# A change to a kernel

A Trainium2 kernel in raw Bass. Each change is traced through the code before it is run; then its result is given, and at the end why.

## The inputs

The reference program's inputs, by name, type and shape:

~~~text
L0_attn_x: float32 [8, 512, 128]
L0_attn_Wa_w: float32 [32, 128]
L0_attn_Wa_b: float32 [32]
L0_attn_log_gamma: float32 []
L0_attn_WB_w: float32 [32, 128]
L0_attn_WB_b: float32 [32]
L0_attn_WC_w: float32 [128, 32]
L0_attn_WC_b: float32 [128]
L0_attn_D_skip: float32 [128]
L0_attn_ln_w: float32 [128]
L0_attn_ln_b: float32 [128]
L0_ffn_norm_scale: float32 [128]
L0_ffn_gate_w: float32 [128, 8]
L0_ffn_gate_b: float32 [8]
L0_ffn_mlp1_w: float32 [8, 128, 512]
L0_ffn_mlp1_b: float32 [8, 512]
L0_ffn_mlp2_w: float32 [8, 256, 128]
L0_ffn_mlp2_b: float32 [8, 128]
~~~

## The kernel

This version passes the check below. Parts that the changes do not touch are left out, as marked.

~~~python
from contextlib import ExitStack
import numpy as np
import concourse.bass as bass
from concourse import mybir
ALU = mybir.AluOpType
ACT = mybir.ActivationFunctionType
AX = mybir.AxisListType
F32 = mybir.dt.float32
F32R = mybir.dt.float32r
I32 = mybir.dt.int32
P = 128
B, T, D = 8, 512, 128
NS = 32
BG = 4
NG = B // BG
TT = T // P
NU = NG * TT
UT = BG * P
NE = 8
HB = 2
L = 8
C1 = T // L
C2 = C1 // L
KB = NS // 2 - 1
EPS = 1e-5
# ... lines 26 to 28 left out
def shape_constants():
    dft = np.zeros((P, 2, NG, P))
    idft = np.zeros((P, 2, NG, P))
# ... lines 32 to 43 left out
    select = np.zeros((2 * NE, NE, P))
    for e in range(NE):
        select[e, e], select[e + NE, e] = 1.0, 1.0
    rank = np.tile(NE - np.arange(NE), (P, 1))
    return {"ident": np.eye(P), "dft": dft, "idft": idft, "select": select, "rank": rank}
def build(nc, x, wab, bab, log_gamma, wc4, rows2, cols3, gate_w, gate_b, w1, b1, w2, b2x2,
          ident, dft, idft, select, rank, out):
    with ExitStack() as ctx:
        def sb(name, shape, dt=F32):
            return ctx.enter_context(nc.sbuf_tensor(name, shape, dt))
        def sem(name):
            return ctx.enter_context(nc.semaphore(name))
# ... lines 56 to 64 stand in the diff
        rows_s = sb("rows_s", [P, 2, D])
        cols_s = sb("cols_s", [P, 3])
        gate_ws = sb("gate_ws", [P, NE])
        gate_bs = sb("gate_bs", [P, NE])
        rank_s = sb("rank_s", [P, NE])
        ident_s = sb("ident_s", [P, P])
# ... lines 71 to 138 stand in the diff
        half_set = sem("half_set")
        dve_chain = sem("dve_chain")
# ... lines 141 to 145 left out
        xn_done = sem("xn_done")
        proj_done = sem("proj_done")
        r0_done = sem("r0_done")
        skip_done = sem("skip_done")
        a_done = sem("a_done")
        u_done = sem("u_done")
        ahat_done = sem("ahat_done")
        uhat_done = sem("uhat_done")
# ... lines 154 to 158 left out
        ucol_done = sem("ucol_done")
        scan_done = sem("scan_done")
        ih_done = sem("ih_done")
        hT_done = sem("hT_done")
        y_done = sem("y_done")
        y_read = sem("y_read")
        y_stats = sem("y_stats")
        y_scales = sem("y_scales")
        yn_done = sem("yn_done")
        x1_done = sem("x1_done")
        x1_stats = sem("x1_stats")
        x1_scales = sem("x1_scales")
        t_done = sem("t_done")
        tTr_done = sem("tTr_done")
        tT_done = sem("tT_done")
        tT_split = sem("tT_split")
        r1_done = sem("r1_done")
# ... lines 176 to 178 left out
        whl_done = sem("whl_done")
        wTr_done = sem("wTr_done")
        wT_done = sem("wT_done")
        gl_ready = sem("gl_ready")
        w_ready = sem("w_ready")
        g_done = sem("g_done")
        l_done = sem("l_done")
# ... lines 186 to 191 stand in the diff
        tr_done = sem("tr_done")
        clip_done = sem("clip_done")
# ... lines 194 to 209 stand in the diff
        out_v = out.rearrange("(g i) (j p) d -> p g j i d", g=NG, p=P)
        @block.sync
        def _(sp):
            for b in range(B):
# ... lines 214 to 230 stand in the diff
            def link(ins):
                chain[0] += 1
                ins.then_inc(pool_chain, 1)
# ... lines 234 to 253 stand in the diff
                pool.wait_ge(r0_done, TT * (b + 1))
                link(pool.tensor_tensor(r, r, rows_s[:, 0:1, :].to_broadcast([P, TT, D]), ALU.mult))
                pool.tensor_tensor(r, r, rows_s[:, 1:2, :].to_broadcast([P, TT, D]),
                                   ALU.add).then_inc(skip_done, 1)
# ... lines 258 to 275 stand in the diff
                                       ALU.add).then_inc(x1_done, 1)
# ... lines 277 to 390 stand in the diff
                if h == 0 and not (first and e < 2):
# ... lines 392 to 421 stand in the diff
            def link(ins):
                chain[0] += 1
                ins.then_inc(dve_chain, 1)
                dve.wait_ge(dve_chain, chain[0])
            def loose(ins):
                chain[0] += 1
                ins.then_inc(dve_chain, 1)
                return chain[0]
            def stats(tiles, which, n, done):
                last = [loose(dve.bn_stats(st[:, n % 2, k, :], tl)) for k, tl in enumerate(tiles)]
                for k in range(BG):
# ... lines 433 to 444 stand in the diff
                if b >= 1:
                    a = b - 1
                    dve.wait_ge(x_scales, a + 1)
                    if a >= 2:
                        dve.wait_ge(zT_done, a - 1)
                    for j in range(TT):
# ... lines 451 to 464 stand in the diff
            dve.tensor_tensor(b2_lo[:], b2_s[:], b2_hi[:].bitcast(F32), ALU.subtract).then_inc(setup, 1)
            dve.wait_ge(sq_done, 2)
            dve.tensor_tensor(gt[:], sq[:, 0, :], sq[:, 1, :], ALU.add).then_inc(mag2_done, 1)
            dve.tensor_scalar(areal[:], areal[:], 1e-8, None, ALU.max).then_inc(guard_done, 1)
            dve.wait_ge(mag_done, 1)
            dve.tensor_scalar(gt[:], gt[:], 1e-8, None, ALU.max).then_inc(guard_done, 1)
# ... lines 471 to 480 left out
            dve.wait_ge(ucol_done, 2)
# ... lines 482 to 540 left out
            carry_level(v2[:, :, :, 1:], S3[:, :, 0:C2 - 1], L, C2 - 1)
            carry_level(S[:, :, :, 1:], S2[:, 0:2, 0:C1 - 1], L, C1 - 1)
            dve.tensor_copy(S[0:B, 0:2, :, :], hreal[:].rearrange("p r (c l) -> p r l c", l=L))\
               .then_inc(scan_done, 1)
            def y_in(n):
                dve.wait_ge(y_done, n + 1)
                dve.wait_ge(skip_done, BG * (n // TT + 1))
                dve.tensor_tensor(R[:, n, :, :], bank[:, Y_BANKS + n % 4, :].rearrange("p (i d) -> p i d", d=D),
# ... lines 549 to 558 stand in the diff
            def t_norm(n):
                dve.wait_ge(x1_scales, n + 1)
                dve.wait_ge(zT_done, B)
                if n >= 2:
                    dve.wait_ge(tTr_done, n - 1)
# ... lines 564 to 575 stand in the diff
            def bc8(v):
                return v.rearrange("p (t o) -> p t o", o=1).to_broadcast([P, NT, NE])
            def bct(v):
                return v.rearrange("p (o e) -> p o e", o=1).to_broadcast([P, NT, NE])
            link(dve.tensor_tensor(lg[:, 0, :, :],
                                   bank[:, LOGITS, 0:NT * NE].rearrange("p (t e) -> p t e", e=NE),
                                   bct(gate_bs[:]), ALU.add))
            for k in range(2):
# ... lines 584 to 588 left out
                if k == 0:
                    flat = "p t e -> p (t e)"
# ... lines 591 to 593 left out
            dve.tensor_tensor(m12[:, 2, :], m12[:, 0, :], m12[:, 1, :], ALU.subtract).then_inc(gap_done, 1)
            dve.tensor_tensor(m12[:, 3, :], m12[:, 1, :], m12[:, 0, :], ALU.subtract).then_inc(gap_done, 1)
# ... lines 596 to 600 left out
            dve.tensor_copy(whl[:, :, 0:NE], whi[:].bitcast(F32)).then_inc(whl_done, 1)
            dve.tensor_tensor(whl[:, :, NE:2 * NE], wtok[:], whi[:].bitcast(F32),
                              ALU.subtract).then_inc(whl_done, 1)
            def glu_half(s, e, h, reused):
# ... lines 605 to 607 left out
                dve.tensor_scalar(gact[:, e % 2, h, :], bank[:, 2 * h, :], b1_s[:, e, 0, h:h + 1],
                                  LIMIT, ALU.add, ALU.min).then_inc(g_done, 1)
            def clip(s, e):
                dve.wait_ge(l_done, s * 2 + 2)
                dve.tensor_scalar(lin[:, e % 2, :, :], lin[:, e % 2, :, :], LIMIT + 1.0, 1.0 - LIMIT,
                                  ALU.min, ALU.max).then_inc(clip_done, 1)
            def combine(s, e, reused):
# ... lines 615 to 627 stand in the diff
                dve.wait_ge(o_done, v + 1)
                for i in range(BG):
                    dve.bn_stats(st[:, 0, i, :], O[:, i, :]).then_inc(o_bn, 1)
            def out_aggregate(v):
# ... lines 632 to 647 stand in the diff
                    glu_half(s, e, 0, not (first and e < 2))
# ... lines 649 to 676 stand in the diff
                    if b >= 2:
                        pe.wait_ge(xn_done, b - 1)
                    turn_four(zT_bank(b), lambda i: Z[:, b % 2, i, :], zT_done)
# ... lines 680 to 703 stand in the diff
                    last = pe.matmul(bank[:, HT_BANK + g, :], idft_s[:, r, g, :],
                                     S[:, r, :, :].rearrange("p l c -> p (l c)"),
                                     start=(r == 0), stop=(r == 1))
                last.then_inc(ih_done, 1)
            def project(n):
                g, j = divmod(n, TT)
                pe.wait_ge(hT_done, g + 1)
                if n >= 4:
                    pe.wait_ge(y_read, n - 3)
                pe.matmul(bank[:, Y_BANKS + n % 4, :], hT[:, g, j * P:(j + 1) * P], wc4_s[:],
# ... lines 714 to 725 stand in the diff
                    last = pe.matmul(bank[:, LOGITS, t * NE:(t + 1) * NE], tT[:, n % 2, i * P:(i + 1) * P],
                                     gate_ws[:], start=True, stop=True)
                last.then_inc(logit_done, 1)
            for n in range(4):
                project(n)
            for n in range(NU + 1):
                if n + 4 < NU:
                    project(n + 4)
                if n < NU:
# ... lines 735 to 749 stand in the diff
            def mlp1_half(u, s, e, h, first):
                k = s * 2 + h
                if not (first and e == 0):
                    pe.wait_ge(g_done, k - 1)
                    pe.wait_ge(l_done, k - 1)
# ... lines 755 to 771 stand in the diff
                                         start=False, stop=False)
# ... lines 773 to 780 stand in the diff
                    s = u * NE + e
                    if not (first and e < 2):
                        pe.wait_ge(wb_done, s - 1)
# ... lines 784 to 803 stand in the diff
def kernel(**inputs):
    import concourse.bacc as bacc
    from concourse.bass_utils import run_bass_kernel_spmd
    a = {k.split("_", 2)[2]: np.asarray(v) for k, v in inputs.items()}
    f = a["x"].dtype
    wab = np.zeros((P, 2, BG, P), f)
    wc4 = np.zeros((P, BG * D), f)
# ... lines 811 to 814 left out
    arrays = {
        "x": a["x"],
        "wab": wab,
        "bab": np.stack([np.tile(a["Wa_b"], BG), np.tile(a["WB_b"], BG)], 1),
        "log_gamma": a["log_gamma"].reshape(1, 1),
        "wc4": wc4,
        "rows2": np.stack([a["D_skip"], a["WC_b"]]),
        "cols3": np.stack([a["ln_w"], a["ln_b"], a["norm_scale"]], 1),
        "gate_w": a["gate_w"],
# ... lines 824 to 830 stand in the diff
    order = ["x", "wab", "bab", "log_gamma", "wc4", "rows2", "cols3", "gate_w", "gate_b", "w1", "b1",
             "w2", "b2x2", "ident", "dft", "idft", "select", "rank"]
    nc = bacc.Bacc("TRN2", target_bir_lowering=False, num_devices=1)
    feeds, args = {}, []
    for name in order:
        arr = np.ascontiguousarray(arrays[name])
# ... lines 837 to 843 left out
~~~

## The check

Each version is built for the chip and then run in the instruction-level simulator with its race detector on. The run must end, and the outputs must be finite and agree with the reference within bounds. A version can fail by a data race, a semaphore race, a deadlock, NaN or inf, wrong values, a read of memory that it has not written, or a refusal by the build. The simulator fills memory that was never written with NaN and refuses most reads of bytes that still belong to an earlier tile.

## Change 1, to the kernel above

~~~diff
--- before.py
+++ after.py
@@ -56,9 +56,6 @@
         bank = ctx.enter_context(nc.psum_tensor("bank", [P, NBANK, 512], F32))
         X = sb("X", [P, NU, BG, D])
         R = sb("R", [P, NU, BG, D])
-        Z = sb("Z", [P, 2, BG, D])
-        xnT = sb("xnT", [P, 2, T])
-        wab_s = sb("wab_s", [P, 2, BG, P])
         bab_s = sb("bab_s", [P, 2])
         gam = sb("gam", [P, 2])
         wc4_s = sb("wc4_s", [P, BG * D])
@@ -71,68 +68,72 @@
         dft_s = sb("dft_s", [P, 2, NG, P])
         dftg = sb("dftg", [P, 2, NG, P])
         idft_s = sb("idft_s", [P, 2, NG, P])
-        w1_st = sb("w1_st", [P, 2, 2 * HB * P])
-        w1_hi = sb("w1_hi", [P, NE, 2, HB, P], F32R)
-        w1_lo = sb("w1_lo", [P, NE, 2, HB, P], F32R)
-        w2_s = sb("w2_s", [P, NE, HB, D])
+        w1_hi = sb("w1_hi", [P, NE, 2 * HB * P], F32R)
+        w1_lo = sb("w1_lo", [P, NE, 2 * HB * P], F32R)
+        w2_hi = sb("w2_hi", [P, NE, HB * D], F32R)
+        w2_lo = sb("w2_lo", [P, NE, HB * D], F32R)
         b1_s = sb("b1_s", [P, NE, 2, HB])
-        b2_s = sb("b2_s", [2 * NE, D])
         b2_hi = sb("b2_hi", [2 * NE, D], F32R)
         b2_lo = sb("b2_lo", [2 * NE, D], F32R)
         sel_r = sb("sel_r", [2 * NE, NE, P], F32R)
         st = sb("st", [P, 2, BG, 6])
         mv = sb("mv", [P, 3, B, BG, 2])
-        nrm = sb("nrm", [P, 3, B, 5, BG])
-        half = sb("half", [P, 8])
-        au = sb("au", [P, 2, NG, T])
-        areal = wab_s[0:B, :, :, :].rearrange("p r i m -> p r (i m)")
-        ureal = sb("ureal", [B, 2, T])
-        hreal = xnT[0:B, :, :]
-        acuc = sb("acuc", [P, 5, L, C1])
-        acol, ucol = acuc[:, 0:3, :, :], acuc[:, 3:5, :, :]
-        S = sb("S", [P, 4, L, C1])
+        nrm = sb("nrm", [P, 3, B, 6, BG])
+        half = sb("half", [P, 2 * BG])
         a2 = sb("a2", [P, 3, C1])
         S2 = sb("S2", [P, 4, C1])
         a3 = sb("a3", [P, 3, C2])
         S3 = sb("S3", [P, 2, C2])
-        pr = sb("pr", [P, 2, 2, L * C1])
-        sq, gt = pr[:, 0, :, :], pr[:, 1, 0, :]
-        hT = sb("hT", [P, NG, T])
-        sel_s = hT[0:2 * NE, :, :].rearrange("p a b -> p (a b)").rearrange("p (e m) -> p e m", m=P)
-        tT = sb("tT", [P, 2, UT])
         tT_hi = sb("tT_hi", [P, NU * UT], F32R)
         tT_lo = sb("tT_lo", [P, NU * UT], F32R)
+        pw_hi = sb("pw_hi", [P, 2, HB, UT], F32R)
+        pw_lo = sb("pw_lo", [P, 2, HB, UT], F32R)
         NT = NU * BG
-        TE = NT * NE
-        w1_flat = w1_st[:].rearrange("p a b -> p (a b)")
-        xn_flat = xnT[:].rearrange("p a b -> p (a b)")
-        def router_view(flat, k, *shape):
-            v = flat[:, k * TE:k * TE + int(np.prod(shape))]
-            names = "abc"[:len(shape)]
-            sizes = dict(zip(names, shape))
-            return v.rearrange(f"p ({' '.join(names)}) -> p {' '.join(names)}", **sizes)
-        lg = router_view(w1_flat, 0, 2, NT, NE)
-        oh = router_view(w1_flat, 2, 2, NT, NE)
-        eq = router_view(xn_flat, 0, NT, NE)
-        wtok = router_view(xn_flat, 1, NT, NE)
-        whl = router_view(xn_flat, 2, NT, 2 * NE)
         m12 = sb("m12", [P, 6, NT])
         whi = sb("whi", [P, NT, NE], F32R)
         wT = sb("wT", [2 * NE, NU * UT], F32R)
+        au = sb("au", [P, 2, NG, T])
+        pr = sb("pr", [P, 2, 2, L * C1])
+        acuc = sb("acuc", [P, 5, L, C1])
+        xnT = sb("xnT", [P, 2, T])
+        Z = sb("Z", [P, 2, BG, D])
+        tT = sb("tT", [P, 2, UT])
+        wab_s = sb("wab_s", [P, 2, BG, P])
+        def part(tensor, start, *shape):
+            names = "abcd"[:len(tensor.shape) - 1]
+            flat = tensor[:].rearrange(f"p {' '.join(names)} -> p ({' '.join(names)})")
+            names = "abcd"[:len(shape)]
+            return flat[:, start:start + int(np.prod(shape))].rearrange(
+                f"p ({' '.join(names)}) -> p {' '.join(names)}", **dict(zip(names, shape)))
+        w_st = part(pr, 0, 4, 512)
+        sel_s = part(tT, 0, NE, P)[0:2 * NE]
+        b2_s = part(S2, 0, D)[0:2 * NE]
+        acol, ucol = acuc[:, 0:3, :, :], acuc[:, 3:5, :, :]
+        sq, gt = pr[:, 0, :, :], pr[:, 1, 0, :]
+        S = part(au, 0, 4, L, C1)
+        areal = part(wab_s, 0, 2, T)[0:B]
+        ureal = part(Z, 0, 2, T)[0:B]
+        hreal = xnT[0:B, :, :]
+        hT = part(acuc, 0, NG, T)
+        TE = NT * NE
+        lg = part(pr, 0, 2, NT, NE)
+        oh = part(pr, 2 * TE, 2, NT, NE)
+        eq = part(xnT, 0, NT, NE)
+        wtok = part(xnT, TE, NT, NE)
+        whl = part(xnT, 2 * TE, NT, 2 * NE)
         gact = au
-        lin = S[:].rearrange("p a l c -> p (a l c)").rearrange("p (b h t) -> p b h t", b=2, h=HB)
+        lin = part(acuc, 0, 2, HB, UT)
         prod = pr
-        pw = acuc[:].rearrange("p a l c -> p (a l c)")[:, 0:2 * HB * UT]\
-            .rearrange("p (b h t) -> p b h t", b=2, h=HB)
-        wb = hT
-        yT = Z[:, 0, :, :].rearrange("p i d -> p (i d)")
-        O = tT[:, 0, :].rearrange("p (i d) -> p i d", d=D)
-        fin = tT[:, 1, :].rearrange("p (i d) -> p i d", d=D)
+        pw = [part(xnT, 0, HB, UT), part(wab_s, 0, HB, UT)]
+        wb = [part(dft_s, 0, 1, UT), part(dftg, 0, 1, UT)]
+        yT = part(Z, 0, UT)
+        O = part(tT, 0, BG, D)
+        fin = part(tT, UT, BG, D)
         x_in = [sem(f"x_in{b}") for b in range(B)]
+        first_in = sem("first_in")
         small_in = sem("small_in")
-        w1_in = [sem("w1_in0"), sem("w1_in1")]
-        w1_split = sem("w1_split")
-        w2_in = sem("w2_in")
+        w_in = [sem(f"w_in{k}") for k in range(4)]
+        w_split = sem("w_split")
         setup = sem("setup")
         gam_sig = sem("gam_sig")
         gam_scaled = sem("gam_scaled")
@@ -186,6 +187,9 @@
         silu_done = sem("silu_done")
         wb_done = sem("wb_done")
         p_done = sem("p_done")
+        hi_done = sem("hi_done")
+        lo0_done = sem("lo0_done")
+        lo1_done = sem("lo1_done")
         pw_done = sem("pw_done")
         y2_done = sem("y2_done")
         yT_done = sem("yT_done")
@@ -194,16 +198,19 @@
         o_done = sem("o_done")
         o_bn = sem("o_bn")
         o_stats = sem("o_stats")
+        o_pow = sem("o_pow")
+        o_neg = sem("o_neg")
         o_scale = sem("o_scale")
         on_done = sem("on_done")
         fin_done = sem("fin_done")
+        fin_free = sem("fin_free")
         out_done = sem("out_done")
         block = ctx.enter_context(nc.Block())
-        NSMALL = 15
+        NFIRST, NSMALL = 4, 11
         def zT_bank(n):
             return bank[:, n % 2, :]
-        A_BANK, U_BANK, AHAT, UHAT, HT_BANK = 2, 4, 6, 0, 2
-        Y_BANKS, LOGITS, WT_BANKS = 4, 2, (3, 4)
+        A_BANK, U_BANK, AHAT, UHAT, HT_BANK = 2, 3, 6, 2, 0
+        Y_BANKS, LOGITS = 4, 2
         Y2, WB, TR = 4, 5, 7
         def tile_of(b, j):
             return (b // BG) * TT + j, b % BG
@@ -214,17 +221,18 @@
                 g, i = divmod(b, BG)
                 sp.dma_start(X[:, g * TT:(g + 1) * TT, i, :],
                              x[b].rearrange("(j p) d -> p j d", p=P)).then_inc(x_in[b], 16)
-            for e in range(NE):
-                if e >= 2:
-                    sp.wait_ge(w1_split, e - 1)
-                sp.dma_start(w1_st[:, e % 2, :], w1[:, e, :]).then_inc(w1_in[e % 2], 16)
-            sp.dma_start(w2_s[:], w2).then_inc(w2_in, 16)
-            def store(u):
+            for n in range(2 * NE):
+                if n >= 4:
+                    sp.wait_ge(w_split, n - 3)
+                src = w1[:, n, :] if n < NE else w2[:, n - NE, :]
+                sp.dma_start(w_st[:, n % 4, 0:src.shape[1]], src).then_inc(w_in[n % 4], 16)
+            sp.sem_inc(fin_free)
+            for u in range(NU):
                 sp.wait_ge(fin_done, u + 1)
                 sp.dma_start(out_v[:, u // TT, u % TT, :, :], fin[:]).then_inc(out_done, 16)
-            for u in range(NU):
-                store(u)
-            sp.wait_ge(out_done, 16 * NU)
+                sp.wait_ge(out_done, 16 * (u + 1))
+                if u < NU - 1:
+                    sp.sem_inc(fin_free)
         @block.gpsimd
         def _(pool):
             chain = [0]
@@ -234,20 +242,15 @@
                 pool.wait_ge(pool_chain, chain[0])
             pool.memset(half[:], -0.5).then_inc(half_set, 1)
             pool.wait_ge(half_set, 1)
-            def one_scale(which, n):
+            def one_scale(which, n, done):
                 v = nrm[:, which, n, :, :]
-                link(pool.tensor_tensor(v[:, 1, :], v[:, 0, :], half[:, 0:BG], ALU.pow))
+                link(pool.tensor_tensor(v[:, 2, :], v[:, 0, :], half[:, 0:BG], ALU.pow))
+                pool.tensor_tensor(v[:, 5, :], v[:, 4, :], v[:, 2, :], ALU.mult).then_inc(done, 1)
             def two_scales(which, n, done):
                 v = nrm[:, which, n, :, :]
-                m = mv[:, which, n, :, :]
-                one_scale(which, n)
-                link(pool.tensor_tensor(v[:, 2, :], m[:, :, 1], v[:, 1, :], ALU.mult))
-                link(pool.tensor_tensor(v[:, 4, :], v[:, 2, :], v[:, 1, :], ALU.mult))
-                link(pool.tensor_scalar(v[:, 2, :], v[:, 4, :], EPS, None, ALU.add))
-                link(pool.tensor_tensor(v[:, 3, :], v[:, 2, :], half[:, 0:BG], ALU.pow))
-                link(pool.tensor_tensor(v[:, 3, :], v[:, 3, :], v[:, 1, :], ALU.mult))
-                link(pool.tensor_tensor(v[:, 2, :], m[:, :, 0], v[:, 1, :], ALU.mult))
-                pool.tensor_scalar(v[:, 4, :], v[:, 2, :], -1.0, None, ALU.mult).then_inc(done, 1)
+                link(pool.tensor_tensor(v[:, 2:4, :], v[:, 0:2, :],
+                                        half[:].rearrange("p (a b) -> p a b", a=2), ALU.pow))
+                pool.tensor_tensor(v[:, 5, :], v[:, 4, :], v[:, 2, :], ALU.mult).then_inc(done, 1)
             def skip_term(b):
                 g, i = divmod(b, BG)
                 r = R[:, g * TT:(g + 1) * TT, i, :]
@@ -258,18 +261,13 @@
             for b in range(B):
                 pool.wait_ge(x_stats, b + 1)
                 two_scales(0, b, x_scales)
-                if b == 2:
-                    pool.wait_ge(small_in, 16 * NSMALL)
-                if b >= 2:
-                    skip_term(b - 2)
-            skip_term(B - 2)
-            skip_term(B - 1)
+            pool.wait_ge(small_in, 16 * NSMALL)
+            for b in range(B):
+                skip_term(b)
             for n in range(NU + 2):
                 if n < NU:
                     pool.wait_ge(y_stats, n + 1)
-                    one_scale_ins = nrm[:, 1, n, :, :]
-                    pool.tensor_tensor(one_scale_ins[:, 1, :], one_scale_ins[:, 0, :], half[:, 0:BG],
-                                       ALU.pow).then_inc(y_scales, 1)
+                    one_scale(1, n, y_scales)
                 if 1 <= n <= NU:
                     pool.wait_ge(yn_done, BG * n)
                     pool.tensor_tensor(X[:, n - 1, :, :], X[:, n - 1, :, :], R[:, n - 1, :, :],
@@ -277,114 +275,137 @@
                 if n >= 2:
                     pool.wait_ge(x1_stats, n - 1)
                     two_scales(2, n - 2, x1_scales)
-            def weigh(s, e):
+            def weigh(s, e, reused):
                 pool.wait_ge(p_done, s + 1)
                 pool.wait_ge(wb_done, s + 1)
-                pool.tensor_tensor(pw[:, e % 2, :, :], prod[:, e % 2, :, :],
-                                   wb[:, e % 2:e % 2 + 1, :].to_broadcast([P, HB, UT]),
-                                   ALU.mult).then_inc(pw_done, 1)
+                if reused:
+                    pool.wait_ge(lo0_done, s - 1)
+                    pool.wait_ge(lo1_done, s - 1)
+                for h in range(HB):
+                    pool.tensor_tensor(pw[e % 2][:, h, :], prod[:, e % 2, h, :], wb[e % 2][:, 0, :],
+                                       ALU.mult).then_inc(pw_done, 1)
+            def low_half(s, e):
+                pool.wait_ge(hi_done, s + 1)
+                pool.tensor_tensor(pw_lo[:, e % 2, 1, :], pw[e % 2][:, 1, :],
+                                   pw_hi[:, e % 2, 1, :].bitcast(F32), ALU.subtract).then_inc(lo1_done, 1)
             def out_scale(v):
                 pool.wait_ge(o_stats, v + 1)
-                pool.tensor_tensor(nrm[:, 0, 0, 1, :], nrm[:, 0, 0, 0, :], half[:, 0:BG],
-                                   ALU.pow).then_inc(o_scale, 1)
+                w = nrm[:, 0, 0, :, :]
+                pool.tensor_tensor(w[:, 2, :], w[:, 0, :], half[:, 0:BG], ALU.pow).then_inc(o_pow, 1)
+                pool.wait_ge(o_pow, v + 1)
+                pool.tensor_tensor(w[:, 5, :], w[:, 4, :], w[:, 2, :], ALU.mult).then_inc(o_scale, 1)
             def out_add(v):
                 pool.wait_ge(on_done, BG * (v + 1))
-                if not isinstance(v, int) or v >= 1:
-                    pool.wait_ge(out_done, 16 * v)
+                pool.wait_ge(fin_free, v + 1)
                 pool.tensor_tensor(fin[:], O[:], X[:, bass.ds(v, 1), :, :].rearrange("p a i d -> p (a i) d"),
                                    ALU.add).then_inc(fin_done, 1)
             def group(u, first):
                 for e in range(NE):
                     s = u * NE + e
-                    if not (first and e < 2):
-                        pool.wait_ge(y2_done, s - 1)
-                    weigh(s, e)
-                    if not first and e == 2:
+                    weigh(s, e, not (first and e < 2))
+                    if not (first and e == 0):
+                        low_half(s - 1, (e - 1) % NE)
+                    if not first and e == 4:
                         out_scale(u - 1)
-                    if not first and e == 3:
+                    if not first and e == 5:
                         out_add(u - 1)
             group(0, True)
             with pool.Fori(1, NU) as u:
                 group(u, False)
+            low_half(NU * NE - 1, NE - 1)
             out_scale(NU - 1)
             out_add(NU - 1)
         @block.scalar
         def _(act):
-            loads = [(ident_s[:], ident), (wab_s[:], wab), (bab_s[:], bab), (cols_s[:], cols3),
-                     (gam[:, 0:1], log_gamma.to_broadcast([P, 1])), (dft_s[:], dft),
-                     (rows_s[:], rows2.rearrange("(o r) d -> o r d", o=1).to_broadcast([P, 2, D])),
-                     (idft_s[:], idft), (wc4_s[:], wc4), (gate_ws[:], gate_w),
-                     (gate_bs[:], gate_b.to_broadcast([P, NE])),
-                     (rank_s[:], rank), (b1_s[:], b1), (b2_s[:], b2x2), (sel_s[:], select)]
-            assert len(loads) == NSMALL
-            for dst, src in loads:
-                act.dma_start(dst, src).then_inc(small_in, 16)
-            act.wait_ge(small_in, 16 * NSMALL)
-            act.activation(gam[:, 1:2], gam[:, 0:1], ACT.Sigmoid).then_inc(gam_sig, 1)
+            first = [(ident_s[:], ident), (cols_s[:], cols3), (wab_s[:], wab), (bab_s[:], bab)]
+            rest = [(gam[:, 0:1], log_gamma.to_broadcast([P, 1])), (dft_s[:], dft),
+                    (rows_s[:], rows2.rearrange("(o r) d -> o r d", o=1).to_broadcast([P, 2, D])),
+                    (sel_s, select), (b1_s[:], b1), (b2_s[:], b2x2),
+                    (idft_s[:], idft), (wc4_s[:], wc4), (gate_ws[:], gate_w),
+                    (gate_bs[:], gate_b.to_broadcast([P, NE])), (rank_s[:], rank)]
+            assert len(first) == NFIRST and len(rest) == NSMALL
+            for loads, arrived in ((first, first_in), (rest, small_in)):
+                for dst, src in loads:
+                    act.dma_start(dst, src).then_inc(arrived, 16)
             def normal_x(b):
                 for j in range(TT):
                     u, i = tile_of(b, j)
                     if j == 0:
                         act.wait_ge(x_scales, b + 1)
                     act.activation(R[:, u, i, :], X[:, u, i, :], ACT.Identity,
-                                   bias=nrm[:, 0, b, 4, j:j + 1],
-                                   scale=nrm[:, 0, b, 1, j:j + 1]).then_inc(r0_done, 1)
+                                   bias=nrm[:, 0, b, 5, j:j + 1],
+                                   scale=nrm[:, 0, b, 2, j:j + 1]).then_inc(r0_done, 1)
             def turn_x(b):
                 act.wait_ge(zT_done, b + 1)
                 if b >= 2:
                     act.wait_ge(proj_done, b - 1)
                 act.activation(xnT[:, b % 2, :], zT_bank(b), ACT.Identity, bias=cols_s[:, 1:2],
                                scale=cols_s[:, 0:1]).then_inc(xn_done, 1)
+            act.wait_ge(first_in, 16 * NFIRST)
             for b in range(B + 1):
-                if b < B:
-                    normal_x(b)
                 if b >= 1:
                     turn_x(b - 1)
                 if b in (BG + 1, B):
                     g = 0 if b == BG + 1 else 1
                     act.wait_ge(proj_done, BG * (g + 1))
-                    act.activation(au[:, 0, g, :], bank[:, A_BANK + g, :], ACT.Tanh,
+                    act.activation(au[:, 0, g, :], bank[:, A_BANK + 2 * g, :], ACT.Tanh,
                                    bias=bab_s[:, 0:1]).then_inc(a_done, 1)
-                    act.activation(au[:, 1, g, :], bank[:, U_BANK + g, :], ACT.Identity,
+                    act.activation(au[:, 1, g, :], bank[:, U_BANK + 2 * g, :], ACT.Identity,
                                    bias=bab_s[:, 1:2]).then_inc(u_done, 1)
+                if b == BG:
+                    act.wait_ge(small_in, 16 * NSMALL)
+                    act.activation(gam[:, 1:2], gam[:, 0:1], ACT.Sigmoid).then_inc(gam_sig, 1)
+                if b < B:
+                    normal_x(b)
             act.wait_ge(ahat_done, 1)
+            act.wait_ge(w_split, 2 * NE)
             act.activation(sq[:], bank[:, AHAT:AHAT + 2, :], ACT.Square).then_inc(sq_done, 1)
             act.activation(areal[:], bank[0:B, AHAT:AHAT + 2, :], ACT.Abs).then_inc(sq_done, 1)
-            act.wait_ge(uhat_done, 1)
-            act.activation(ucol[:], bank[:, UHAT:UHAT + 2, :].rearrange("p r (c l) -> p r l c", l=L),
-                           ACT.Identity).then_inc(ucol_done, 1)
-            act.activation(ureal[:], bank[0:B, UHAT:UHAT + 2, :], ACT.Identity).then_inc(ucol_done, 1)
             act.wait_ge(mag2_done, 1)
             act.activation(gt[:], gt[:], ACT.Sqrt).then_inc(mag_done, 1)
             act.wait_ge(guard_done, 2)
             act.activation(gt[:], gt[:], ACT.Sigmoid, bias=2.0, scale=-2.0).then_inc(gate_done, 1)
             act.activation(areal[:], areal[:], ACT.Sigmoid, bias=2.0, scale=-2.0).then_inc(gate_done, 1)
+            act.wait_ge(uhat_done, 1)
+            act.activation(ureal[:], bank[0:B, UHAT:UHAT + 2, :], ACT.Identity).then_inc(ucol_done, 1)
+            act.activation(ucol[:], bank[:, UHAT:UHAT + 2, :].rearrange("p r (c l) -> p r l c", l=L),
+                           ACT.Identity).then_inc(ucol_done, 1)
             for g in range(NG):
                 act.wait_ge(ih_done, g + 1)
                 act.activation(hT[:, g, :].rearrange("p (c l) -> p l c", l=L),
                                bank[:, HT_BANK + g, :].rearrange("p (l c) -> p l c", l=L),
                                ACT.Identity).then_inc(hT_done, 1)
-            for n in range(NU + 1):
+            for n in range(NU + 4):
                 if n < NU:
-                    act.wait_ge(x1_scales, n + 1)
+                    act.wait_ge(y_scales, n + 1)
                     for i in range(BG):
-                        act.activation(R[:, n, i, :], X[:, n, i, :], ACT.Identity,
-                                       bias=nrm[:, 2, n, 4, i:i + 1],
-                                       scale=nrm[:, 2, n, 1, i:i + 1]).then_inc(r1_done, 1)
-                if n >= 1:
-                    m = n - 1
+                        act.activation(R[:, n, i, :], R[:, n, i, :], ACT.Identity,
+                                       bias=nrm[:, 1, n, 5, i:i + 1],
+                                       scale=nrm[:, 1, n, 2, i:i + 1]).then_inc(yn_done, 1)
+                if 2 <= n < NU + 2:
+                    m = n - 2
+                    act.wait_ge(x1_scales, m + 1)
+                    for i in range(BG):
+                        act.activation(R[:, m, i, :], X[:, m, i, :], ACT.Identity,
+                                       bias=nrm[:, 2, m, 5, i:i + 1],
+                                       scale=nrm[:, 2, m, 2, i:i + 1]).then_inc(r1_done, 1)
+                if 3 <= n < NU + 3:
+                    m = n - 3
                     act.wait_ge(tTr_done, m + 1)
                     if m >= 2:
                         act.wait_ge(tT_split, m - 1)
                         act.wait_ge(logit_done, m - 1)
                     act.activation(tT[:, m % 2, :], zT_bank(m), ACT.Identity,
                                    scale=cols_s[:, 2:3]).then_inc(tT_done, 1)
+                    act.activation(tT_hi[:, m * UT:(m + 1) * UT], zT_bank(m), ACT.Identity,
+                                   scale=cols_s[:, 2:3]).then_inc(tT_done, 1)
             act.wait_ge(gap_done, 2)
             act.activation(m12[:, 4:6, :], m12[:, 2:4, :], ACT.Sigmoid).then_inc(prob_done, 1)
-            for n in range(NU):
+            def weights_in(n):
                 act.wait_ge(wTr_done, n + 1)
-                act.activation(wT[:, n * UT:(n + 1) * UT], bank[0:2 * NE, WT_BANKS[n % 2], :],
+                act.activation(wT[:, n * UT:(n + 1) * UT], bank[0:2 * NE, TR, :],
                                ACT.Identity).then_inc(wT_done, 1)
+            weights_in(0)
             def linear_half(s, e, h, first):
                 k = s * 2 + h
                 act.wait_ge(gl_ready, k + 1)
@@ -392,30 +413,47 @@
                     act.wait_ge(p_done, s - 1)
                 act.activation(lin[:, e % 2, h, :], bank[:, 2 * h + 1, :], ACT.Identity,
                                bias=b1_s[:, e, 1, h:h + 1]).then_inc(l_done, 1)
+            def high_halves(s, e, reused):
+                act.wait_ge(pw_done, s * 2 + 2)
+                if reused:
+                    act.wait_ge(y2_done, s - 1)
+                act.activation(pw_hi[:, e % 2, :, :], pw[e % 2], ACT.Identity).then_inc(hi_done, 1)
+            def evacuate_y(v):
+                act.wait_ge(y2_done, (v + 1) * NE)
+                act.activation(yT[:], bank[:, Y2, :], ACT.Identity).then_inc(yT_done, 1)
+            def out_norm(v):
+                act.wait_ge(o_scale, v + 1)
+                for i in range(BG):
+                    act.activation(O[:, i, :], O[:, i, :], ACT.Identity, bias=nrm[:, 0, 0, 5, i:i + 1],
+                                   scale=nrm[:, 0, 0, 2, i:i + 1]).then_inc(on_done, 1)
             def group(u, first):
                 for e in range(NE):
                     s = u * NE + e
                     act.wait_ge(w_ready, s + 1)
                     if not (first and e < 2):
-                        act.wait_ge(pw_done, s - 1)
-                    act.activation(wb[:, e % 2, :], bank[:, WB + e % 2, :], ACT.Copy,
+                        act.wait_ge(pw_done, s * 2 - 2)
+                    act.activation(wb[e % 2][:, 0, :], bank[:, WB + e % 2, :], ACT.Copy,
                                    scale=1.0 / ALPHA).then_inc(wb_done, 1)
+                    if e == 3 and not first:
+                        evacuate_y(u - 1)
                     linear_half(s, e, 0, first)
+                    if not (first and e < 2):
+                        high_halves(s - 2, (e - 2) % NE, not (first and e < 4))
                     linear_half(s, e, 1, first)
                     act.wait_ge(g_done, s * 2 + 2)
                     act.activation(gact[:, e % 2, :, :], gact[:, e % 2, :, :], ACT.Silu,
                                    scale=ALPHA).then_inc(silu_done, 1)
-                    if e == 1 and not first:
-                        evacuate_y(u - 1)
-            def evacuate_y(v):
-                act.wait_ge(y2_done, (v + 1) * NE)
-                if not isinstance(v, int) or v >= 1:
-                    act.wait_ge(tr_done, v)
-                act.activation(yT[:], bank[:, Y2, :], ACT.Identity).then_inc(yT_done, 1)
+                    if first and e < NU - 1:
+                        weights_in(e + 1)
+                    if e == 6 and not first:
+                        out_norm(u - 1)
             group(0, True)
             with act.Fori(1, NU) as u:
                 group(u, False)
+            high_halves(NU * NE - 2, NE - 2, True)
+            high_halves(NU * NE - 1, NE - 1, True)
             evacuate_y(NU - 1)
+            out_norm(NU - 1)
         @block.vector
         def _(dve):
             chain = [0]
@@ -433,12 +471,25 @@
                     dve.wait_ge(dve_chain, last[k])
                     end = loose(dve.bn_aggr(mv[:, which, n, k, :], st[:, n % 2, k, :]))
                 dve.wait_ge(dve_chain, end)
-                dve.tensor_scalar(nrm[:, which, n, 0, :], mv[:, which, n, :, 1], EPS, None,
-                                  ALU.add).then_inc(done, 1)
+                v, m = nrm[:, which, n, :, :], mv[:, which, n, :, :]
+                loose(dve.tensor_scalar(v[:, 0, :], m[:, :, 1], EPS, None, ALU.add))
+                if which != 1:
+                    loose(dve.tensor_scalar(v[:, 1, :], m[:, :, 1], 1.0 + EPS, EPS * EPS,
+                                            ALU.mult, ALU.add))
+                dve.tensor_scalar(v[:, 4, :], m[:, :, 0], -1.0, None, ALU.mult).then_inc(done, 1)
             def scaled(dst, src, which, n, k, col, done):
                 dve.tensor_scalar(dst, src, mv[:, which, n, k, 0:1], nrm[:, which, n, col, k:k + 1],
                                   ALU.subtract, ALU.mult).then_inc(done, 1)
+            def split_weights(n):
+                dve.wait_ge(w_in[n % 4], 16 * (n // 4 + 1))
+                hi, lo = (w1_hi[:, n, :], w1_lo[:, n, :]) if n < NE else (w2_hi[:, n - NE, :], w2_lo[:, n - NE, :])
+                wv = w_st[:, n % 4, 0:hi.shape[1]]
+                link(dve.tensor_copy(hi, wv))
+                dve.tensor_tensor(lo, wv, hi.bitcast(F32), ALU.subtract).then_inc(w_split, 1)
             for b in range(B + 1):
+                if b >= 3:
+                    for n in range(3 * (b - 3), min(3 * (b - 2), 2 * NE)):
+                        split_weights(n)
                 if b < B:
                     dve.wait_ge(x_in[b], 16)
                     stats([X[:, tile_of(b, j)[0], b % BG, :] for j in range(TT)], 0, b, x_stats)
@@ -451,14 +502,6 @@
                         scaled(Z[:, a % 2, j, :], X[:, tile_of(a, j)[0], a % BG, :], 0, a, j, 3, z_done)
             dve.wait_ge(gam_sig, 1)
             dve.tensor_scalar(dftg[:], dft_s[:], gam[:, 1:2], None, ALU.mult).then_inc(gam_scaled, 1)
-            for e in range(NE):
-                dve.wait_ge(w1_in[e % 2], 16 * (e // 2 + 1))
-                wv = w1_st[:, e % 2, :]
-                hi = w1_hi[:, e, :, :, :].rearrange("p a b c -> p (a b c)")
-                lo = w1_lo[:, e, :, :, :].rearrange("p a b c -> p (a b c)")
-                link(dve.tensor_copy(hi, wv))
-                dve.tensor_tensor(lo, wv, hi.bitcast(F32), ALU.subtract).then_inc(w1_split, 1)
-            dve.wait_ge(small_in, 16 * NSMALL)
             dve.tensor_scalar(b1_s[:, :, 1, :], b1_s[:, :, 1, :], 1.0, None, ALU.add).then_inc(setup, 1)
             dve.tensor_copy(sel_r[:], sel_s[:]).then_inc(setup, 1)
             link(dve.tensor_copy(b2_hi[:], b2_s[:]))
@@ -549,10 +592,6 @@
                                   R[:, n, :, :], ALU.add).then_inc(y_read, 1)
                 dve.wait_ge(y_read, n + 1)
                 stats([R[:, n, i, :] for i in range(BG)], 1, n, y_stats)
-            def y_norm(n):
-                dve.wait_ge(y_scales, n + 1)
-                for i in range(BG):
-                    scaled(R[:, n, i, :], R[:, n, i, :], 1, n, i, 1, yn_done)
             def x1_stat(n):
                 dve.wait_ge(x1_done, n + 1)
                 stats([X[:, n, i, :] for i in range(BG)], 2, n, x1_stats)
@@ -564,12 +603,11 @@
                 for i in range(BG):
                     scaled(Z[:, n % 2, i, :], X[:, n, i, :], 2, n, i, 3, t_done)
             def t_split(n):
-                dve.wait_ge(tT_done, n + 1)
+                dve.wait_ge(tT_done, 2 * (n + 1))
                 hi, lo = tT_hi[:, n * UT:(n + 1) * UT], tT_lo[:, n * UT:(n + 1) * UT]
-                link(dve.tensor_copy(hi, tT[:, n % 2, :]))
                 dve.tensor_tensor(lo, tT[:, n % 2, :], hi.bitcast(F32), ALU.subtract).then_inc(tT_split, 1)
-            for n in range(NU + 4):
-                for lag, stage in enumerate((y_in, y_norm, x1_stat, t_norm, t_split)):
+            for n in range(NU + 5):
+                for lag, stage in ((0, y_in), (2, x1_stat), (3, t_norm), (4, t_split)):
                     if 0 <= n - lag < NU:
                         stage(n - lag)
             dve.wait_ge(logit_done, NU)
@@ -615,13 +653,15 @@
                 dve.wait_ge(clip_done, s + 1)
                 dve.wait_ge(silu_done, s + 1)
                 if reused:
-                    dve.wait_ge(pw_done, s - 1)
+                    dve.wait_ge(pw_done, s * 2 - 2)
                 dve.tensor_tensor(prod[:, e % 2, :, :], lin[:, e % 2, :, :], gact[:, e % 2, :, :],
                                   ALU.mult).then_inc(p_done, 1)
+            def low_half(s, e):
+                dve.wait_ge(hi_done, s + 1)
+                dve.tensor_tensor(pw_lo[:, e % 2, 0, :], pw[e % 2][:, 0, :],
+                                  pw_hi[:, e % 2, 0, :].bitcast(F32), ALU.subtract).then_inc(lo0_done, 1)
             def out_in(v):
                 dve.wait_ge(tr_done, v + 1)
-                if not isinstance(v, int) or v >= 1:
-                    dve.wait_ge(fin_done, v)
                 dve.tensor_tensor(O[:], bank[:, TR, :].rearrange("p (i d) -> p i d", d=D),
                                   R[:, bass.ds(v, 1), :, :].rearrange("p a i d -> p (a i) d"),
                                   ALU.add).then_inc(o_done, 1)
@@ -632,16 +672,14 @@
                 for i in range(BG):
                     dve.bn_aggr(mv[:, 0, 0, i, :], st[:, 0, i, :]).then_inc(o_bn, 1)
                 dve.wait_ge(o_bn, (v + 1) * 2 * BG)
+                dve.tensor_scalar(nrm[:, 0, 0, 4, :], mv[:, 0, 0, :, 0], -1.0, None,
+                                  ALU.mult).then_inc(o_neg, 1)
                 dve.tensor_scalar(nrm[:, 0, 0, 0, :], mv[:, 0, 0, :, 1], EPS, None,
                                   ALU.add).then_inc(o_stats, 1)
-            def out_norm(v):
-                dve.wait_ge(o_scale, v + 1)
-                for i in range(BG):
-                    scaled(O[:, i, :], O[:, i, :], 0, 0, i, 1, on_done)
             def group(u, first):
                 for e in range(NE):
                     s = u * NE + e
-                    if not first and e == 3:
+                    if not first and e == 5:
                         dve.wait_ge(o_bn, (u - 1) * 2 * BG + BG)
                     if not (first and e == 0):
                         clip(s - 1, (e - 1) % NE)
@@ -649,28 +687,37 @@
                     if not (first and e == 0):
                         combine(s - 1, (e - 1) % NE, not (first and e < 3))
                     glu_half(s, e, 1, True)
-                    if not first and e == 2:
+                    if not (first and e < 2):
+                        low_half(s - 2, (e - 2) % NE)
+                    if not first and e == 4:
                         out_in(u - 1)
-                    if not first and e == 3:
+                    if not first and e == 5:
                         out_aggregate(u - 1)
-                    if not first and e == 4:
-                        out_norm(u - 1)
             group(0, True)
             with dve.Fori(1, NU) as u:
                 group(u, False)
             clip(NU * NE - 1, NE - 1)
             combine(NU * NE - 1, NE - 1, True)
+            low_half(NU * NE - 2, NE - 2)
+            low_half(NU * NE - 1, NE - 1)
             out_in(NU - 1)
             dve.wait_ge(o_bn, (NU - 1) * 2 * BG + BG)
             out_aggregate(NU - 1)
-            out_norm(NU - 1)
         @block.tensor
         def _(pe):
-            pe.wait_ge(small_in, 16 * NSMALL)
+            pe.wait_ge(first_in, 16 * NFIRST)
             def turn_four(dst, src, done):
                 for i in range(BG):
                     last = pe.transpose(dst[:, i * P:(i + 1) * P], src(i), ident_s[:])
                 last.then_inc(done, 1)
+            def transform(g):
+                for done, to, table, k in ((a_done, AHAT, dftg, 0), (u_done, UHAT, dft_s, 1)):
+                    pe.wait_ge(done, g + 1)
+                    for r in range(2):
+                        last = pe.matmul(bank[:, to + r, :], table[:, r, g, :], au[:, k, g, :],
+                                         start=(g == 0), stop=(g == NG - 1))
+                    if g == NG - 1:
+                        last.then_inc((ahat_done, uhat_done)[k], 1)
             for b in range(B + 1):
                 if b < B:
                     pe.wait_ge(z_done, TT * (b + 1))
@@ -680,24 +727,15 @@
                 if b >= 1:
                     g, i = divmod(b - 1, BG)
                     pe.wait_ge(xn_done, b)
-                    for r, to in ((0, A_BANK), (1, U_BANK)):
-                        last = pe.matmul(bank[:, to + g, :], wab_s[:, r, i, :], xnT[:, (b - 1) % 2, :],
-                                         start=(i == 0), stop=(i == BG - 1))
+                    for r in range(2):
+                        last = pe.matmul(bank[:, A_BANK + 2 * g + r, :], wab_s[:, r, i, :],
+                                         xnT[:, (b - 1) % 2, :], start=(i == 0), stop=(i == BG - 1))
                     last.then_inc(proj_done, 1)
-            pe.wait_ge(gam_scaled, 1)
-            for r in range(2):
-                for g in range(NG):
-                    pe.wait_ge(a_done, g + 1)
-                    last = pe.matmul(bank[:, AHAT + r, :], dftg[:, r, g, :], au[:, 0, g, :],
-                                     start=(g == 0), stop=(g == NG - 1))
-            last.then_inc(ahat_done, 1)
-            pe.wait_ge(u_done, NG)
-            pe.wait_ge(xn_done, B)
-            for r in range(2):
-                for g in range(NG):
-                    last = pe.matmul(bank[:, UHAT + r, :], dft_s[:, r, g, :], au[:, 1, g, :],
-                                     start=(g == 0), stop=(g == NG - 1))
-            last.then_inc(uhat_done, 1)
+                if b == BG + 2:
+                    pe.wait_ge(small_in, 16 * NSMALL)
+                    pe.wait_ge(gam_scaled, 1)
+                    transform(0)
+            transform(1)
             pe.wait_ge(scan_done, 1)
             for g in range(NG):
                 for r in range(2):
@@ -714,12 +752,12 @@
                           start=True, stop=True).then_inc(y_done, 1)
             def turn_t(n):
                 pe.wait_ge(t_done, BG * (n + 1))
-                pe.wait_ge(ucol_done, 2)
+                pe.wait_ge(hT_done, NG)
                 if n >= 2:
-                    pe.wait_ge(tT_done, n - 1)
+                    pe.wait_ge(tT_done, 2 * (n - 1))
                 turn_four(zT_bank(n), lambda i: Z[:, n % 2, i, :], tTr_done)
             def logits(n):
-                pe.wait_ge(tT_done, n + 1)
+                pe.wait_ge(tT_done, 2 * n + 1)
                 pe.wait_ge(hT_done, NG)
                 for i in range(BG):
                     t = n * BG + i
@@ -735,15 +773,15 @@
                     turn_t(n)
                 if n >= 1:
                     logits(n - 1)
-            pe.wait_ge(whl_done, 2)
-            pe.wait_ge(y_read, NU)
-            for n in range(NU):
-                if n >= 2:
-                    pe.wait_ge(wT_done, n - 1)
+            def turn_weights(n):
+                if n >= 1:
+                    pe.wait_ge(wT_done, n)
                 for i in range(BG):
-                    last = pe.transpose(bank[0:2 * NE, WT_BANKS[n % 2], i * P:(i + 1) * P],
+                    last = pe.transpose(bank[0:2 * NE, TR, i * P:(i + 1) * P],
                                         whl[:, n * BG + i, :], ident_s[:])
                 last.then_inc(wTr_done, 1)
+            pe.wait_ge(whl_done, 2)
+            turn_weights(0)
             def weights_out(u, e):
                 pe.matmul(bank[:, WB + e % 2, :], sel_r[:, e, :], wT[:, bass.ds(u * UT, UT)],
                           start=True, stop=True).then_inc(w_ready, 1)
@@ -755,17 +793,24 @@
                 hi, lo = tT_hi[:, bass.ds(u * UT, UT)], tT_lo[:, bass.ds(u * UT, UT)]
                 for r in range(2):
                     dst = bank[:, 2 * h + r, :]
-                    pe.matmul(dst, w1_hi[:, e, r, h, :], hi, start=True, stop=False)
-                    pe.matmul(dst, w1_hi[:, e, r, h, :], lo, start=False, stop=False)
-                    last = pe.matmul(dst, w1_lo[:, e, r, h, :], hi, start=False, stop=True)
+                    c = (r * HB + h) * P
+                    whi_, wlo_ = w1_hi[:, e, c:c + P], w1_lo[:, e, c:c + P]
+                    pe.matmul(dst, whi_, hi, start=True, stop=False)
+                    pe.matmul(dst, whi_, lo, start=False, stop=False)
+                    last = pe.matmul(dst, wlo_, hi, start=False, stop=True)
                 last.then_inc(gl_ready, 1)
             def mlp2(u, s, e, first):
                 if e == 0 and not first:
                     pe.wait_ge(yT_done, u)
-                pe.wait_ge(pw_done, s + 1)
+                pe.wait_ge(lo0_done, s + 1)
+                pe.wait_ge(lo1_done, s + 1)
+                y = bank[:, Y2, :]
                 for h in range(HB):
-                    last = pe.matmul(bank[:, Y2, :], w2_s[:, e, h, :], pw[:, e % 2, h, :],
-                                     start=(e == 0 and h == 0), stop=(e == NE - 1 and h == HB - 1))
+                    whi_, wlo_ = w2_hi[:, e, h * D:(h + 1) * D], w2_lo[:, e, h * D:(h + 1) * D]
+                    hi, lo = pw_hi[:, e % 2, h, :], pw_lo[:, e % 2, h, :]
+                    pe.matmul(y, whi_, hi, start=(e == 0 and h == 0), stop=False)
+                    pe.matmul(y, whi_, lo, start=False, stop=False)
+                    last = pe.matmul(y, wlo_, hi, start=False, stop=(e == NE - 1 and h == HB - 1))
                 if e == 0:
                     for part in (b2_hi, b2_lo):
                         last = pe.matmul(bank[:, Y2, :], part[:], wT[:, bass.ds(u * UT, UT)],
@@ -773,8 +818,6 @@
                 last.then_inc(y2_done, 1)
             def turn_y(v):
                 pe.wait_ge(yT_done, v + 1)
-                if not isinstance(v, int) or v >= 1:
-                    pe.wait_ge(o_done, v)
                 turn_four(bank[:, TR, :], lambda i: yT[:, i * P:(i + 1) * P], tr_done)
             def group(u, first):
                 for e in range(NE):
@@ -784,20 +827,22 @@
                     mlp1_half(u, s, e, 0, first)
                     weights_out(u, e)
                     mlp1_half(u, s, e, 1, first)
-                    if e >= 2:
-                        mlp2(u, s - 2, e - 2, first)
+                    if e >= 3:
+                        mlp2(u, s - 3, e - 3, first)
                     elif not first:
-                        mlp2(u - 1, s - 2, e + NE - 2, False)
-                    if e == 2 and not first:
+                        mlp2(u - 1, s - 3, e + NE - 3, False)
+                    if e == 3 and not first:
                         turn_y(u - 1)
+                    if first and e < NU - 1:
+                        turn_weights(e + 1)
             pe.wait_ge(setup, 3)
-            pe.wait_ge(w1_split, NE)
+            pe.wait_ge(w_split, 2 * NE)
             pe.wait_ge(tT_split, NU)
-            pe.wait_ge(wT_done, NU)
-            pe.wait_ge(w2_in, 16)
+            pe.wait_ge(wT_done, 1)
             group(0, True)
             with pe.Fori(1, NU) as u:
                 group(u, False)
+            mlp2(NU - 1, NU * NE - 3, NE - 3, False)
             mlp2(NU - 1, NU * NE - 2, NE - 2, False)
             mlp2(NU - 1, NU * NE - 1, NE - 1, False)
             turn_y(NU - 1)
@@ -824,7 +869,7 @@
         "gate_b": a["gate_b"].reshape(1, NE),
         "w1": a["mlp1_w"].reshape(NE, D, HB * P, 2).transpose(1, 0, 3, 2).reshape(P, NE, 2 * HB * P),
         "b1": a["mlp1_b"].reshape(NE, HB, P, 2).transpose(2, 0, 3, 1),
-        "w2": a["mlp2_w"].reshape(NE, HB, P, D).transpose(2, 0, 1, 3),
+        "w2": a["mlp2_w"].reshape(NE, HB, P, D).transpose(2, 0, 1, 3).reshape(P, NE, HB * D),
         "b2x2": np.concatenate([a["mlp2_b"], a["mlp2_b"]]),
     }
     arrays |= {k: v.astype(np.float32) for k, v in shape_constants().items()}
~~~

### Trace

1. Hunks in order.
- Buffers: most scratch becomes `part(...)` views. `w_st`, `lg`, `oh` and `sq` lie in `pr`; `S` in `au`; `hT` and `lin` in `acuc`; `ureal` and `yT` in `Z`; `sel_s`, `O` and `fin` in `tT`; `b2_s` in `S2`; `eq`, `wtok`, `whl` and `pw[0]` in `xnT`; `pw[1]` and `areal` in `wab_s`; `wb` in `dft_s` and `dftg`.
- New `w2_hi/lo` and `pw_hi/lo` (F32R). New semaphores `first_in`, `w_in`, `w_split`, `hi_done`, `lo0_done`, `lo1_done`, `o_pow`, `o_neg`, `fin_free`.
- PSUM bank constants move; `WT_BANKS` goes and `TR` (bank 7) serves the weight transposes.
- Sync: four-slot weight loading, stores paced by `fin_free`.
- Pool: fewer scale operations, `weigh` per half, new `low_half`.
- ACT: split constant loads, normalisation moved in, `weights_in`, `high_halves`, `out_norm`.
- DVE: `split_weights`, removed norms, new lags, `low_half`.
- PE: `transform` per group, `turn_weights` spread over the first expert group, mlp2 with hi/lo parts and lag 3.
- Host: `w2` reshaped.

2. Sizes: NG = 2, TT = 4, NU = 8, UT = 512, NT = 32, TE = 256. `pr` and `au` have 2048 elements, `acuc` 2560, and `xnT`, `wab_s`, `Z`, `tT`, `dft_s` 512 to 1024. `w_st` takes 4*512 = 2048, which is `pr` exactly; `S` takes 4*8*64 = 2048, which is `au` exactly; `wb[0]` takes 512 of `dft_s`. The views fit.

3. Can a weight DMA into `w_st` meet `sq` in `pr`? Load n waits `w_split >= n - 3`, and slot n % 4 was last read by split n-4, the (n-3)th increment. The first loads n = 0..3 have no wait and need none. ACT runs `act.wait_ge(w_split, 2 * NE)` before writing `sq`. `w_in[n % 4]` is awaited at 16*(n//4+1), with one load in flight per semaphore. That closes it.

4. Does `S` overwrite `au` while PE still reads it? The scan follows `dve.wait_ge(ucol_done, 2)`; ACT increments that after `uhat_done`, raised by the last transform matmul. The lines between 481 and 541 are left out, but that wait stands before them. `hT` in `acuc` is written after `ih_done`, hence after `scan_done`. Closed by those waits.

5. PSUM of the projections: group g uses banks 2+2g and 3+2g, so 2, 3 then 4, 5. `transform(0)` writes UHAT banks 2, 3 after `u_done >= 1`, which follows the ACT reads of banks 2 and 3. AHAT takes 6, 7. HT_BANK 0, 1 comes after `scan_done`, and `turn_t` waits `hT_done >= NG` before reusing banks 0 and 1. LOGITS in bank 2 also waits `hT_done`, and ACT issued its `ucol` read before that. No collision here.

6. Small views: `b2_s` in `S2` and `sel_s` in `tT` arrive under `small_in`; DVE reaches them only after `gam_sig`, which ACT raises after `act.wait_ge(small_in, 16 * NSMALL)`. `tT` is rewritten by ACT only after `tTr_done`, which lies behind `t_done` from DVE's later work. `ureal` in `Z` is read in the scan, ahead of `t_norm` on the same queue, and between them DVE waits in `y_in` for `y_done`, which follows `scan_done`. These hold.

7. `xnT` now holds two things late in the kernel. `eq` occupies elements 0..255, `wtok` 256..511, and `whl = part(xnT, 2 * TE, NT, 2 * NE)` 512..1023. `pw[0] = part(xnT, 0, HB, UT)` is 0..1023, with half h = 1 exactly on `whl`. Are all reads of `whl` over before `pw[0]` is first written? The old text put `pw` in `acuc` and did all eight weight transposes before `group(0, True)`.

8. Readers of `whl`: `turn_weights(n)` transposes `whl[:, n * BG + i, :]`, elements 512+64n to 512+64n+63. `turn_weights(0)` runs before the group; inside it, `if first and e < NU - 1: turn_weights(e + 1)` gives n = 1 at the end of e = 0, n = 2 after e = 1, up to n = 7 after e = 6. Its only wait is `pe.wait_ge(wT_done, n)`.

9. Writer: Pool's `weigh(0, 0, False)` waits `p_done >= 1` and `wb_done >= 1`, then for h = 0, 1 writes `pw[0][:, h, :]`. With `reused` False there is no other wait. No semaphore raised by `turn_weights` is awaited by Pool, so any protection must come through `p_done` or `wb_done`.

10. What does `p_done = 1` imply? DVE `combine(0)` stands after `glu_half(1, 1, 0)`, which consumes the first half of expert 1 (its guard lines 605 to 607 are left out, but `bank[:, 2 * h, :]` comes from that matmul). PE issues that matmul after `turn_weights(1)`, and the Trainium skill, on TensorE, states that matmuls complete in program order; n = 1 is therefore over. `turn_weights(2)` is issued after expert 1's second half, which nothing before `p_done = 1` consumes. `wb_done = 1` needs only `w_ready = 1`. So n = 2 is not ordered before the Pool write.

11. Is the Pool write perhaps ordered before n = 2 instead? PE at e = 1 and e = 2 waits on `g_done`, `l_done`, `wb_done` and `wT_done`, all from DVE or ACT and none following Pool's `pw_done`; ACT's first wait on `pw_done` is in `wb` for e = 2 and `high_halves(0)`, after `weights_in(2)`'s predecessor work. `turn_weights(2)` needs `wT_done >= 2`, which `weights_in(1)` raises after expert 0's Silu, with no Pool dependence. Neither order exists: PE reads 640..703 while Pool writes 512..1023, unordered.

12. Trip e = 3 goes further: PE runs `mlp2(0, 0, 0)` behind `lo0_done` and `lo1_done >= 1`, which follow the Pool write. Then `turn_weights(4)` reads elements 768..831, already replaced by products. The weights of groups 4 to 7 are therefore wrong on every schedule, even without a detector.

13. Remaining places: `pw_hi` reuse waits `y2_done >= s - 1`; `pw` reuse waits both low halves; `fin_free` counts to v+1 before `fin` is written. `yT` is rewritten after `y2_done >= 8(v+1)`, and PE's `turn_y(v-1)` precedes those matmuls. No earlier fault appears.

14. Weighing: the `whl`/`pw[0]` overlap is the fault. Its unordered pair at n = 2 is met before the ordered overwrite at n = 4 can show in the output, so the race detector should speak first, with wrong values as the alternative. The forecast is a data race on `xnT` between Pool and PE.

Verdict before the run: it fails with a data race (chance of passing: 3 in 100).

### Result

The version failed with a data race.

~~~text
RaceCondition: Single-core race (core 0)
WRITE(xnT) without proper synchronization with prior op READ(xnT) which is PE instruction #167, but this WRITE is only synchronized with PE instructions through #159.
Prior Instruction I-2483 :  PE Matmult wait:S[wT_done]>=2 out=[dt.float32@bank_set+3584:[[4096, 16], [1, 128]]] in=[dt.float32@ident_s_set:[[128, 128], [1, 128]], dt.float32@xnT_set+640:[[1024, 128], [1, 16]]] start_tensor_calc=True stop_tensor_calc=True is_transpose=True tile_size=(128, 32) tile_position=(0, 0) 
Current Instruction I-272 :  PL TensorTensor out=[dt.float32@xnT_set+512:[[1024, 128], [1, 512]]] in=[dt.float32@pr_set+512:[[2048, 128], [1, 512]], dt.float32@dft_s_set:[[512, 128], [1, 512]]] op=AluOpType.mult  update:S[pw_done]++1
~~~

## Trying a fix

Steps 10 and 11 found it: PE #167 is `turn_weights(2)` reading `xnT` from 640, and Pool's unordered write from 512 is half 1 of `pw[0]`. `whl` must survive through `turn_weights(7)`; the upper half of `Z`, unused after the last `turn_t`, offers that without moving the spread transposes.

~~~diff
--- before.py
+++ after.py
@@ -121,5 +121,5 @@
         eq = part(xnT, 0, NT, NE)
         wtok = part(xnT, TE, NT, NE)
-        whl = part(xnT, 2 * TE, NT, 2 * NE)
+        whl = part(Z, UT, NT, 2 * NE)
         gact = au
         lin = part(acuc, 0, 2, HB, UT)
~~~

`whl` takes elements 512 to 1023 of `Z`; `yT` keeps 0 to 511. DVE waits `logit_done >= NU` before writing `whl`, and PE raises that after its last `Z` transpose. No later printed write touches the upper half, so groups 2 to 7 keep their weights. The remaining risk is an ordering fault in the expert pipeline that this early stop hid; the chains through `hi_done`, `pw_done` and `y2_done` appear to cover its removed waits. Chance of passing: 87 in 100.

The patched version passed the check.

The pass confirms that `whl` in the upper half of `Z` lets the spread `turn_weights` calls and Pool's products coexist, and that nothing which the check reports stood behind the race; the patched version was not run on a chip. The patch cures the fault: it adds no wait, keeps the spread transposes and gives up no part of the change. No other printed place needs mending.

## Why change 1 failed

The rule, from the message, is that a write must be ordered after an earlier read of the same bytes. Before the change `pw` lay in `acuc`, away from `whl`, and all eight transposes were issued before `group(0, True)`.

A chip would be harmed: PE passes `lo1_done`, hence Pool's write, before `turn_weights(4)`, which reads products in place of weights on every schedule (not run).

The trace in hindsight. The forecast was right. Steps 7 to 11 decided it: the overlap, the readers, and the bound that `p_done` gives. Step 10 leaned on the left-out start of `glu_half` (its wait for the PE matmul); the message's #159, eight instructions before #167, settles that doubt. Step 6 took the scan's read of `ureal` from left-out lines; the patched version still keeps `ureal` in `Z` and passed, which fits that placement. Step 12's ordered overwrite has the same cause; the patched version lacks it too, since `whl` no longer lies in `xnT` and `yT` fills only elements 0 to 511 of `Z`.

To carry over. When a change both re-homes scratch views and moves a reader later, list the element range of every view on the tensor and check that the new writer's waits cover the last moved read, not just the first ones.
